# A change to a kernel

A Trainium2 kernel in Tile for eight cores. Each change is traced through the code before it is run; then its result is given, and at the end why.

## The inputs

From the reference program:

~~~python
kernel_name = 'mk_seq_postln_d1_jaxref_r8_30e129'
~~~

The reference program's inputs, by name, type and shape, before any split over the cores:

~~~text
L0_attn_x: bfloat16 [16, 512, 128]
L0_attn_w_qkv: bfloat16 [128, 384]
L0_attn_b_qkv: bfloat16 [384]
L0_attn_w_proj: bfloat16 [128, 128]
L0_attn_b_proj: bfloat16 [128]
L0_ffn_attn_nw: bfloat16 [128]
L0_ffn_attn_nb: bfloat16 [128]
L0_ffn_wg: bfloat16 [128, 8]
L0_ffn_inter_w: bfloat16 [8, 128, 512]
L0_ffn_inter_b: bfloat16 [8, 512]
L0_ffn_output_w: bfloat16 [8, 512, 128]
L0_ffn_output_b: bfloat16 [8, 128]
L0_ffn_res_inter_w: bfloat16 [128, 512]
L0_ffn_res_inter_b: bfloat16 [512]
L0_ffn_res_output_w: bfloat16 [512, 128]
L0_ffn_res_output_b: bfloat16 [128]
L0_ffn_res_coef: bfloat16 [128, 2]
~~~

## The kernel

This version passes the check below.

~~~python
import math
from contextlib import ExitStack, nullcontext
import concourse.tile as tile
from concourse import bass, mybir
from concourse.libnrt import (
    PhysicalAddress,
    get_dma_mask_from_physical,
    logical_to_physical_core_id,
)
F32 = mybir.dt.float32
BF = mybir.dt.bfloat16
F16 = mybir.dt.float16
I32 = mybir.dt.int32
ALU = mybir.AluOpType
AF = mybir.ActivationFunctionType
AX = mybir.AxisListType
NE = 8
NB = 15
ND = NB - NE
SL = NB * 64
CAP = 1024
ISQ = 128.0 ** -0.5
GROUP = [list(range(8))]
def input_shard_spec():
    cores = ("core_a", "core_b", "hbm")
    return {"L0_attn_x": (cores, None, None), "L0_ffn_inter_w": (cores, None, None),
            "L0_ffn_inter_b": (cores, None), "L0_ffn_output_w": (cores, None, None)}
def kernel(tc, ins, outs):
    nc = tc.nc
    V, S, G, PE, SP = nc.vector, nc.scalar, nc.gpsimd, nc.tensor, nc.sync
    out = outs[0]
    x = ins["L0_attn_x"]
    pid = nc.vector.partition_id()
    with ExitStack() as es:
        cp = es.enter_context(tc.tile_pool(name="const", bufs=1))
        wp = es.enter_context(tc.tile_pool(name="work", bufs=2))
        pp = es.enter_context(tc.psum_pool(name="ps", bufs=4))
        def ct(shape, dt, name):
            return cp.tile(shape, dt, name=name)
        def wt(shape, dt, name, bufs=None):
            return wp.tile(shape, dt, name=name)
        def ps(b, shape=(128, 512), dt=F32):
            return pp.tile(list(shape), dt, name=f"ps{b}", bufs=2 if b == "x" else 3)
        cnt_mine = ct([16, NE], F32, "cnt_mine")
        cnt_all = ct([16, 8, NE], F32, "cnt_all")
        recv = ct([128, 8, 2, 512], BF, "recv")
        xb = [ct([128, 4, 128], BF, f"xb{b}") for b in range(2)]
        SP.dma_start(out=xb[0][:], in_=x[0].rearrange("(p j) d -> p j d", j=4))
        wqkv = ct([128, 384], BF, "wqkv")
        S.dma_start(out=wqkv[:], in_=ins["L0_attn_w_qkv"][:, :])
        wpj = ct([128, 128], BF, "wpj")
        S.dma_start(out=wpj[:], in_=ins["L0_attn_w_proj"][:, :])
        bcol = ct([128, 3], BF, "bcol")
        SP.dma_start(out=bcol[:], in_=ins["L0_attn_b_qkv"].rearrange("(c p) -> p c", p=128))
        bprow = ct([1, 128], BF, "bprow")
        S.dma_start(out=bprow[:], in_=ins["L0_attn_b_proj"].rearrange("(o d) -> o d", o=1))
        SP.dma_start(out=xb[1][:], in_=x[1].rearrange("(p j) d -> p j d", j=4))
        ncol = ct([128, 2], BF, "ncol")
        SP.dma_start(out=ncol[:, 0:1], in_=ins["L0_ffn_attn_nw"].rearrange("(p o) -> p o", o=1))
        SP.dma_start(out=ncol[:, 1:2], in_=ins["L0_ffn_attn_nb"].rearrange("(p o) -> p o", o=1))
        w1r = ct([128, 512], BF, "w1r")
        SP.dma_start(out=w1r[:], in_=ins["L0_ffn_inter_w"][0])
        b1 = ct([1, 512], BF, "b1")
        SP.dma_start(out=b1[:], in_=ins["L0_ffn_inter_b"][:, :])
        Wm = ct([128, 1024], BF, "Wm")
        S.dma_start(out=Wm[:, 512:1024].rearrange("p (c m) -> p c m", c=4),
                    in_=ins["L0_ffn_output_w"][0].rearrange("(c p) m -> p c m", p=128))
        W = ct([128, NE, 1024], BF, "W")
        Wf = W[:].rearrange("p e i -> p (e i)")
        wgc = ct([128, 10], BF, "wgc")
        SP.dma_start(out=wgc[:, 0:8], in_=ins["L0_ffn_wg"][:, :])
        SP.dma_start(out=wgc[:, 8:10], in_=ins["L0_ffn_res_coef"][:, :])
        rb1 = ct([1, 512], BF, "rb1")
        SP.dma_start(out=rb1[:], in_=ins["L0_ffn_res_inter_b"].rearrange("(o d) -> o d", o=1))
        rw1r = ct([128, 512], BF, "rw1r")
        SP.dma_start(out=rw1r[:], in_=ins["L0_ffn_res_inter_w"][:, :])
        onesbf = ct([128, 128], BF, "onesbf")
        V.memset(onesbf[:], 1.0)
        identbf = ct([128, 128], BF, "identbf")
        G.affine_select(out=identbf[:], in_=onesbf[:], pattern=[[1, 128]], compare_op=ALU.is_equal,
                        fill=0.0, base=0, channel_multiplier=-1)
        ident32 = ct([128, 128], F32, "ident32")
        V.tensor_copy(ident32[:], identbf[:])
        ident16 = ct([128, 128], F16, "ident16")
        V.tensor_copy(ident16[:], identbf[:])
        ones32 = ct([16, 128], F32, "ones32")
        V.memset(ones32[:], 1.0 / 16.0)
        epsc = ct([128, 3], F32, "epsc")
        V.memset(epsc[:, 0:1], 1e-5)
        V.memset(epsc[:, 1:2], 1e-17)
        V.memset(epsc[:, 2:3], -math.log(2.0))
        avg32 = ct([128, 128], F32, "avg32")
        V.memset(avg32[:], 1.0 / 128.0)
        m64 = ct([128, NE], F32, "m64")
        V.memset(m64[:], -64.0)
        erank = ct([128, NE], F32, "erank")
        G.iota(erank[:], pattern=[[-1, NE]], base=NE, channel_multiplier=0, allow_small_or_imprecise_dtypes=True)
        lstrict = ct([128, 128], BF, "lstrict")
        G.affine_select(out=lstrict[:], in_=onesbf[:], pattern=[[1, 128]], compare_op=ALU.is_gt,
                        fill=0.0, base=0, channel_multiplier=-1)
        lincl = ct([128, 128], BF, "lincl")
        G.affine_select(out=lincl[:], in_=onesbf[:], pattern=[[1, 128]], compare_op=ALU.is_ge,
                        fill=0.0, base=0, channel_multiplier=-1)
        def late_setup():
            G.dma_start(out=rw2[:], in_=ins["L0_ffn_res_output_w"].rearrange("(c p) m -> p c m", p=128))
            G.iota(e64[:], pattern=[[64, NE]], base=0, channel_multiplier=0, allow_small_or_imprecise_dtypes=True)
            G.iota(kend[:], pattern=[[64, ND], [-64, NE]], base=448 - 64, channel_multiplier=0,
                   allow_small_or_imprecise_dtypes=True)
            G.iota(pidx[:], pattern=[[0, 1]], base=0, channel_multiplier=1, allow_small_or_imprecise_dtypes=True)
            G.iota(iota_s[:], pattern=[[1, SL]], base=0, channel_multiplier=0, allow_small_or_imprecise_dtypes=True)
            G.iota(sidx[:], pattern=[[128, 8]], base=0, channel_multiplier=1, allow_small_or_imprecise_dtypes=True)
            G.dma_start(out=rb2[0:1, :], in_=ins["L0_ffn_res_output_b"].rearrange("(o d) -> o d", o=1))
            G.dma_start(out=b2[0:8, :], in_=ins["L0_ffn_output_b"][:, :])
            G.memset(mhalf[:], -0.5)
            G.memset(phalf[:], 0.5)
            G.memset(rtab[:, 0:8], 1.0)
            G.memset(rtab[:, 8:16], 0.0)
        rw1 = ct([128, 512], BF, "rw1")
        rw2 = ct([128, 4, 128], BF, "rw2")
        rb2 = ct([128, 128], BF, "rb2")
        b2 = ct([128, 128], BF, "b2")
        for t in (rb2, b2):
            V.memset(t[:], 0.0)
        iota_s = ct([128, SL], F16, "iota_s")
        sidx = ct([128, 8], F32, "sidx")
        kend = ct([128, ND, NE], F32, "kend")
        e64 = ct([128, NE], F32, "e64")
        pidx = ct([128, 1], F32, "pidx")
        mhalf = ct([128, 8], F32, "mhalf")
        phalf = ct([128, 8], F32, "phalf")
        rtab = ct([16, 16], F32, "rtab")
        ncf = ct([128, 2], F32, "ncf")
        nw, nb = ncf[:, 0:1], ncf[:, 1:2]
        dcol = ct([128, 1], F32, "dcol")
        fa = ct([128, 128], BF, "fa")
        avgbf = ct([1, 128], BF, "avgbf")
        V.memset(avgbf[:], 1.0 / 128)
        mv_all = ct([128, 2, 4, 2], F32, "mv_all")
        L_all = ct([128, 2, 4, 10], F32, "L_all")
        m8_all = ct([128, 2, 4], F32, "m8_all")
        wgf = ct([128, 10], F32, "wgf")
        wgn = ct([128, 10], F32, "wgn")
        lb = ct([128, 10], F32, "lb")
        S.preload_act_table_set("natural_log_exp_and_others")
        wT = ct([128, 3, 128], BF, "wT")
        p0 = ps("x", (128, 3, 128), BF)
        for i in range(3):
            PE.transpose(p0[:, i], wqkv[:, i * 128:(i + 1) * 128], identbf[:])
        V.tensor_copy(wT[:], p0[:])
        p1 = ps("x", (128, 512))
        PE.matmul(p1[:, 0:128], lhsT=wT[:, 0], rhs=wT[:, 1], start=True, stop=True)
        PE.matmul(p1[:, 128:256], lhsT=wT[:, 2], rhs=wpj[:], start=True, stop=True)
        mq16 = ct([128, 128], F16, "mq16")
        wvp16 = ct([128, 128], F16, "wvp16")
        cb = ct([128, 1], F32, "cb")
        cvb = ct([128, 128], F32, "cvb")
        V.tensor_copy(mq16[:], p1[:, 0:128])
        S.copy(wvp16[:], p1[:, 128:256])
        p2 = ps("x", (128, 512))
        PE.matmul(p2[:, 256:257], lhsT=wT[:, 1], rhs=bcol[:, 0:1], start=True, stop=True)
        V.tensor_copy(cb[:], p2[:, 256:257])
        PE.matmul(p2[:, 384:512], lhsT=bcol[:, 2:3].to_broadcast([128, 128]), rhs=wpj[:], start=True, stop=False)
        PE.matmul(p2[:, 384:512], lhsT=onesbf[0:1, :], rhs=bprow[:], start=False, stop=True)
        V.tensor_copy(cvb[:], p2[:, 384:512])
        state = [dict(), dict()]
        def attention(b):
            st = state[b]
            xT = wt([128, 512], F16, "xT")
            pt = ps(b, (128, 512), BF)
            for j in range(4):
                PE.transpose(pt[:, j * 128:(j + 1) * 128], xb[b][:, j], identbf[:])
            V.tensor_copy(xT[:], pt[:])
            g16 = wt([128, 512], F16, "g16")
            pg = ps(b)
            PE.matmul(pg[:], lhsT=mq16[:], rhs=xT[:], start=True, stop=True)
            S.activation(g16[:], pg[:], AF.Identity, bias=cb[:])
            xcv = wt([128, 4, 128], F32, "xcv")
            G.tensor_tensor(xcv[:], xb[b][:], cvb[:].unsqueeze(1).to_broadcast([128, 4, 128]), op=ALU.add)
            nmax = wt([128, 4], BF, "nmax")
            for q in range(4):
                pq = ps(b)
                with tc.issue_after(state[0]["last_pq"].ins) if b else nullcontext():
                    st["last_pq"] = PE.matmul(pq[:], lhsT=g16[:, q * 128:(q + 1) * 128], rhs=xT[:], start=True, stop=True)
                with tc.issue_after(state[0]["last_max"].ins) if b else nullcontext():
                    st["last_max"] = V.tensor_reduce(nmax[:, q:q + 1], pq[:], axis=AX.X, op=ALU.max, negate=True)
            v16 = wt([128, 4, 129], F16, "v16")
            V.memset(v16[:, :, 128:129], 1.0)
            pv = ps(b, (128, 4, 128))
            for k in range(4):
                PE.matmul(pv[:, k], lhsT=xT[:, k * 128:(k + 1) * 128], rhs=wvp16[:], start=True, stop=True)
            S.copy(v16[:, :, 0:128], pv[:])
            pT = wt([128, 4, 512], F16, "pT")
            for k in range(4):
                pk = ps(b)
                PE.matmul(pk[:], lhsT=xT[:, k * 128:(k + 1) * 128], rhs=g16[:], start=True, stop=False)
                for q in range(4):
                    st["last_pk"] = PE.matmul(pk[:, q * 128:(q + 1) * 128], lhsT=nmax[:, q:q + 1].to_broadcast([128, 128]),
                              rhs=identbf[:], start=False, stop=(q == 3))
                st["last_exp"] = S.activation(pT[:, k], pk[:], AF.Exp, scale=ISQ)
            y = wt([128, 4, 128], F32, "y")
            rs = wt([128, 4], F32, "rs")
            bst = wt([128, 4, 6], F32, "bst")
            mv = mv_all[:, b]
            for h in range(2):
                pa = ps(b, (128, 2, 256))
                for i in range(2):
                    j = 2 * h + i
                    for k in range(4):
                        PE.matmul(pa[:, i, 0:129], lhsT=pT[:, k, j * 128:(j + 1) * 128], rhs=v16[:, k],
                                  start=(k == 0), stop=(k == 3))
                V.reciprocal(rs[:, 2 * h:2 * h + 2], pa[:, :, 128])
                for i in range(2):
                    j = 2 * h + i
                    V.scalar_tensor_tensor(y[:, j], pa[:, i, 0:128], rs[:, j:j + 1], xcv[:, j],
                                           op0=ALU.mult, op1=ALU.add)
                    V.bn_stats(bst[:, j], y[:, j])
                    V.bn_aggr(mv[:, j], bst[:, j])
            st.update(y=y, mv=mv)
        def logits(b):
            st = state[b]
            y, mv = st["y"], st["mv"]
            lv = wt([128, 4], F32, "lv")
            rr = wt([128, 4], F32, "rr")
            if b == 0:
                S.activation(lv[:], mv[:, :, 1], AF.Ln, bias=epsc[:, 1:2])
                st["rr_exp"] = S.activation(rr[:], lv[:], AF.Exp, scale=-0.5)
            else:
                G.tensor_scalar(lv[:], mv[:, :, 1], 1e-17, None, op0=ALU.add)
                G.tensor_tensor(rr[:], lv[:], mhalf[:, 0:4], op=ALU.pow)
            py = ps(b, (128, 4, 128))
            yT = wt([128, 512], F32, "yT")
            for h in range(2):
                for j in (2 * h, 2 * h + 1):
                    PE.transpose(py[:, j], y[:, j], ident32[:])
                S.copy(yT[:, h * 256:(h + 1) * 256], py[:, 2 * h:2 * h + 2].rearrange("p j t -> p (j t)"))
            pl = ps(b, (128, 4, 10))
            for j in range(4):
                PE.matmul(pl[:, j], lhsT=yT[:, j * 128:(j + 1) * 128], rhs=wgn[:], start=True, stop=True)
            nm1 = wt([128, 4], F32, "nm1")
            G.tensor_tensor(nm1[:], mv[:, :, 0], rr[:], op=ALU.mult)
            G.tensor_scalar(nm1[:], nm1[:], -1.0, 1.0, op0=ALU.mult, op1=ALU.add)
            z16 = wt([128, 4, 128], BF, "z16")
            for j in (0, 1):
                S.activation(z16[:, j], y[:, j], AF.Identity, bias=nm1[:, j:j + 1], scale=rr[:, j:j + 1])
            for j in (2, 3):
                G.tensor_scalar(z16[:, j], y[:, j], rr[:, j:j + 1], nm1[:, j:j + 1], op0=ALU.mult, op1=ALU.add)
            st.update(z16=z16, rr=rr, pl=pl)
        def transpose_z(b):
            st = state[b]
            pz = ps(b, (128, 512), BF)
            for j in range(4):
                PE.transpose(pz[:, j * 128:(j + 1) * 128], st["z16"][:, j], identbf[:])
            aT16 = wt([128, 512], BF, "aT16")
            S.copy(aT16[:], pz[:])
            st["aT16"] = aT16
        def fold_n():
            V.tensor_copy(ncf[:], ncol[:])
            V.tensor_tensor(dcol[:], nb, nw, op=ALU.subtract)
            V.tensor_scalar(dcol[:], dcol[:], 1.0 / 128, None, op0=ALU.mult)
            V.tensor_scalar(fa[:], identbf[:], nw, dcol[:], op0=ALU.mult, op1=ALU.add)
        def fold_g():
            G.tensor_scalar(wgf[:], wgc[:], nw, None, op0=ALU.mult)
            pw = ps("x", (128, 2, 10))
            with tc.issue_after(state[0]["last_pk"].ins):
                PE.matmul(pw[:, 0], lhsT=avg32[:], rhs=wgf[:], start=True, stop=True)
                PE.matmul(pw[:, 1], lhsT=ncol[:, 1:2].to_broadcast([128, 128]), rhs=wgc[:], start=True, stop=True)
            with tc.issue_after(state[0]["last_max"].ins):
                V.tensor_tensor(wgn[:], wgf[:], pw[:, 0], op=ALU.subtract)
                V.tensor_copy(lb[:], pw[:, 1])
        def fold_w(dst, w, b):
            pf = ps("x")
            PE.matmul(pf[:], lhsT=fa[:], rhs=w, start=True, stop=False)
            PE.matmul(pf[:], lhsT=avgbf[:], rhs=b, start=False, stop=True)
            S.copy(dst, pf[:])
        def routing(b):
            st = state[b]
            L = L_all[:, b]
            with tc.issue_after(state[0]["last_P"].ins) if b else nullcontext():
                V.tensor_tensor(L, st["pl"][:], st["rr"][:].unsqueeze(2).to_broadcast([128, 4, 10]), op=ALU.mult)
                V.tensor_tensor(L, L, lb[:].unsqueeze(1).to_broadcast([128, 4, 10]), op=ALU.add)
            L8 = L[:, :, 0:8]
            m8 = m8_all[:, b]
            V.tensor_reduce(m8, L8, axis=AX.X, op=ALU.max)
            m8b = m8.unsqueeze(2).to_broadcast([128, 4, 8])
            er = erank[:].unsqueeze(1).to_broadcast([128, 4, 8])
            t1 = wt([128, 4, 8], F32, "t1")
            V.tensor_tensor(t1[:], L8, m8b, op=ALU.is_equal)
            V.tensor_tensor(t1[:], t1[:], er, op=ALU.mult)
            ix = wt([128, 4], F32, "ix")
            V.tensor_reduce(ix[:], t1[:], axis=AX.X, op=ALU.max)
            mask = wt([128, 4, 8], BF, "mask")
            V.tensor_tensor(mask[:], er, ix[:].unsqueeze(2).to_broadcast([128, 4, 8]), op=ALU.is_equal)
            pc = ps(b, (128, 5, 8))
            for ji in range(4):
                PE.matmul(pc[:, 4], lhsT=onesbf[:], rhs=mask[:, ji], start=(ji == 0), stop=(ji == 3))
            for jo in range(4):
                for ji in range(4):
                    PE.matmul(pc[:, jo], lhsT=(lincl if ji < jo else lstrict)[:], rhs=mask[:, ji],
                              start=(ji == 0), stop=(ji == 3))
            loc = pc[:, 0:4]
            em = wt([128, 4], F32, "em")
            V.tensor_scalar(em[:], ix[:], -64.0, 512.0, op0=ALU.mult, op1=ALU.add)
            pad = wt([128, NE], I32, "pad")
            V.tensor_scalar(pad[:], pc[:, 4], -1.0, 63.0, op0=ALU.add, op1=ALU.max)
            V.tensor_scalar(pad[:], pad[:], -64, None, op0=ALU.bitwise_and)
            dd = wt([128, NE + 1], F32, "dd")
            V.memset(dd[:, 0:1], 448.0)
            V.tensor_tensor_scan(dd[:, 1:NE + 1], m64[:], pad[:], 448.0, op0=ALU.add, op1=ALU.add)
            bc = lambda t: t.unsqueeze(1).to_broadcast([128, 4, 8])
            t3 = wt([128, 4, 8], F32, "t3")
            V.tensor_tensor(t3[:], mask[:], loc, op=ALU.mult)
            rank = wt([128, 4], F32, "rank")
            V.tensor_reduce(rank[:], t3[:], axis=AX.X, op=ALU.add)
            t2 = wt([128, 4, 8], F32, "t2")
            V.tensor_tensor(t2[:], mask[:], bc(dd[:, 0:NE]), op=ALU.mult)
            dm = wt([128, 4], F32, "dm")
            V.tensor_reduce(dm[:], t2[:], axis=AX.X, op=ALU.add)
            V.tensor_tensor(em[:], em[:], rank[:], op=ALU.add)
            pos = wt([128, 4], F32, "pos")
            V.scalar_tensor_tensor(pos[:], rank[:], 64.0, dm[:], op0=ALU.is_ge, op1=ALU.mult)
            V.tensor_tensor(pos[:], pos[:], em[:], op=ALU.add)
            pos16 = wt([128, 4], F16, "pos16")
            V.tensor_copy(pos16[:], pos[:])
            cmp = wt([128, ND, NE], F32, "cmp")
            V.tensor_tensor(cmp[:], kend[:], dd[:, 1:NE + 1].unsqueeze(1).to_broadcast([128, ND, NE]), op=ALU.is_ge)
            ebs = wt([128, ND], F32, "ebs")
            V.tensor_reduce(ebs[:], cmp[:], axis=AX.X, op=ALU.add)
            ebi = wt([1, 8], I32, "ebi")
            V.tensor_scalar(ebi[:, 0:ND], ebs[0:1, :], 7.0, None, op0=ALU.min)
            wov = wt([128, ND, 1024], BF, "wov")
            for k in range(ND):
                reg = SP.value_load(ebi[0:1, k:k + 1], min_val=0, max_val=7)
                SP.dma_start(out=wov[:, k], in_=Wf[:, bass.ds(reg * 1024, 1024)])
            P = wt([128, 4, SL], BF, "P")
            for j in range(4):
                st["last_P"] = V.tensor_scalar(P[:, j], iota_s[:], pos[:, j:j + 1], None, op0=ALU.is_equal)
            pb = ps(b)
            for j in range(4):
                PE.matmul(pb[:, j * 128:(j + 1) * 128], lhsT=pos16[:, j:j + 1].to_broadcast([128, 128]),
                          rhs=ident16[:], start=True, stop=True)
            posb = wt([128, 512], F16, "posb")
            S.copy(posb[:], pb[:])
            e1 = wt([128, NB], BF, "e1")
            G.tensor_copy(e1[:, 0:8], identbf[:, 0:8])
            G.tensor_scalar(e1[:, 8:NB], ebs[:], 7.0, pidx[:], op0=ALU.min, op1=ALU.is_equal)
            cnt = wt([128, NE], F32, "cnt")
            S.copy(cnt[:], pc[:, 4])
            st.update(mask=mask, cnt=cnt, rank=rank, wov=wov, e1=e1, P=P, posb=posb)
        def gate():
            L = L_all[:].rearrange("p b j e -> p (b j) e")
            mv = mv_all[:].rearrange("p b j t -> p (b j) t")
            m8 = m8_all[:].rearrange("p b j -> p (b j)")
            lv = ct([128, 8], F32, "lv8")
            sd = ct([128, 8], F32, "sd")
            G.tensor_scalar(lv[:], mv[:, :, 1], 0.25, 0.25e-5, op0=ALU.mult, op1=ALU.add)
            G.tensor_tensor(sd[:], lv[:], phalf[:], op=ALU.pow)
            ef = ct([128, 8], F32, "ef")
            G.tensor_scalar(ef[:], mv[:, :, 1], 1e-5 / 4, 1e-10 / 4, op0=ALU.mult, op1=ALU.add)
            sub = ct([128, 8, 10], F32, "sub")
            G.tensor_tensor(sub[:, :, 0:8], L[:, :, 0:8], m8.unsqueeze(2).to_broadcast([128, 8, 8]), op=ALU.subtract)
            m2 = ct([128, 8], F32, "m2")
            den = ct([128, 8, 10], F32, "den")
            gs = ct([128, 2, 8], F32, "gs")
            with tc.issue_after(state[1]["last_P"].ins):
                V.tensor_tensor(m2[:], L[:, :, 8], L[:, :, 9], op=ALU.max)
                V.tensor_tensor(sub[:, :, 8:10], L[:, :, 8:10], m2[:].unsqueeze(2).to_broadcast([128, 8, 2]),
                                op=ALU.subtract)
                with tc.issue_after(state[1]["gelu_set"].ins):
                    S.activation(sub[:], sub[:], AF.Tanh, scale=0.5)
                V.tensor_scalar(den[:], sub[:], -1.0, 1.0, op0=ALU.mult, op1=ALU.add)
                V.reciprocal(den[:], den[:])
                V.scalar_tensor_tensor(sub[:], sub[:], 1.0, den[:], op0=ALU.add, op1=ALU.mult)
                V.tensor_reduce(gs[:, 0], sub[:, :, 0:8], axis=AX.X, op=ALU.add)
                V.tensor_reduce(gs[:, 1], sub[:, :, 8:10], axis=AX.X, op=ALU.add)
                V.reciprocal(gs[:], gs[:])
            g1 = ct([128, 2, 8], F32, "g1")
            G.tensor_tensor(g1[:], gs[:], sd[:].unsqueeze(1).to_broadcast([128, 2, 8]), op=ALU.mult)
            c0 = ct([128, 8], F32, "c0")
            G.tensor_tensor(c0[:], sub[:, :, 8], g1[:, 1], op=ALU.mult)
            c1 = ct([128, 8], F32, "c1")
            G.tensor_tensor(c1[:], sub[:, :, 9], g1[:, 1], op=ALU.mult)
            G.tensor_tensor(c1[:], c1[:], gs[:, 0], op=ALU.mult)
            for b in range(2):
                state[b].update(c0=c0[:, 4 * b:4 * b + 4], c1=c1[:, 4 * b:4 * b + 4], ef=ef[:, 4 * b:4 * b + 4])
        def build_c(b):
            st = state[b]
            C = wt([128, 8, 512], BF, "C")
            for s in range(8):
                eng = G if s in (3, 7) else V
                with tc.issue_after(state[1]["last_P"].ins) if eng is V else nullcontext():
                    eng.tensor_scalar(C[:, s], st["posb"][:], sidx[:, s:s + 1], None, op0=ALU.is_equal)
            st["C"] = C
        def resmlp_in(b):
            st = state[b]
            hr = wt([128, 4, 512], BF, "hr")
            for c in range(4):
                ph = ps("x")
                PE.matmul(ph[:], lhsT=rw1[:, c * 128:(c + 1) * 128], rhs=st["aT16"][:], start=True, stop=True)
                with tc.issue_after(state[1]["gelu_set"].ins):
                    S.activation(hr[:, c], ph[:], AF.Gelu_apprx_tanh)
            st["hr"] = hr
        def resmlp_out(b):
            st = state[b]
            hr = st["hr"]
            pr = ps("x", (128, 4, 128))
            for j in range(4):
                PE.matmul(pr[:, j], lhsT=onesbf[:], rhs=rb2[:], start=True, stop=False)
                for c in range(4):
                    PE.matmul(pr[:, j], lhsT=hr[:, c, j * 128:(j + 1) * 128], rhs=rw2[:, c], start=False, stop=(c == 3))
            t = wt([128, 4, 128], F32, "tmix")
            for j in range(4):
                V.scalar_tensor_tensor(t[:, j], pr[:, j], st["c0"][:, j:j + 1], st["y"][:, j], op0=ALU.mult, op1=ALU.add)
            st["t"] = t
        def experts(b):
            st = state[b]
            P, e1, wov = st["P"], st["e1"], st["wov"]
            xdT = wt([128, SL], BF, "xdT")
            for lo, hi in ((0, 512), (512, SL)):
                px = ps(b)
                for j in range(4):
                    PE.matmul(px[:, 0:hi - lo], lhsT=st["z16"][:, j], rhs=P[:, j, lo:hi], start=(j == 0), stop=(j == 3))
                if lo == 0:
                    S.copy(xdT[:, lo:hi], px[:, 0:hi - lo])
                elif b == 0:
                    S.copy(xdT[:, lo:hi], px[:, 0:hi - lo])
                else:
                    V.tensor_copy(xdT[:, lo:hi], px[:, 0:hi - lo])
            eo = [wt([128, 4, 128], BF, f"eo{g}") for g in range(2)]
            for g, (k0, k1) in enumerate(((0, NE), (NE, NB))):
                n = k1 - k0
                wsrc = W if g == 0 else wov
                eb = e1[:, k0:k1].unsqueeze(2).to_broadcast([128, n, 64])
                hT = wt([128, 4, 512], BF, "hT")
                for c in range(4):
                    ph = ps(b)
                    for i in range(n):
                        PE.matmul(ph[:, i * 64:(i + 1) * 64], lhsT=wsrc[:, i, c * 128:(c + 1) * 128],
                                  rhs=xdT[:, (k0 + i) * 64:(k0 + i + 1) * 64], start=True, stop=True)
                    with tc.issue_after(state[1]["gelu_set"].ins):
                        st["last_gelu"] = S.activation(hT[:, c, 0:n * 64], ph[:, 0:n * 64], AF.Gelu_apprx_tanh)
                po = ps(b)
                PE.matmul(po[:, 0:n * 64].rearrange("p (k s) -> p k s", s=64), lhsT=b2[:], rhs=eb, start=True, stop=False)
                for i in range(n):
                    for c in range(4):
                        PE.matmul(po[:, i * 64:(i + 1) * 64], lhsT=wsrc[:, i, 512 + c * 128:640 + c * 128],
                                  rhs=hT[:, c, i * 64:(i + 1) * 64], start=False, stop=(i == n - 1 and c == 3))
                eoT = wt([128, 512], BF, "eoT")
                if g == 0:
                    V.tensor_copy(eoT[:, 0:n * 64], po[:, 0:n * 64])
                else:
                    S.copy(eoT[:, 0:n * 64], po[:, 0:n * 64])
                pe = ps(b, (128, 4, 128), BF)
                for s in range(4):
                    w_ = min(128, n * 64 - s * 128)
                    PE.transpose(pe[0:w_, s], eoT[:, s * 128:s * 128 + w_], identbf[:])
                if g == 0:
                    V.tensor_copy(eo[0][:], pe[:])
                else:
                    V.tensor_copy(eo[1][:, 0:3], pe[:, 0:3])
                    V.tensor_copy(eo[1][0:64, 3], pe[0:64, 3])
            st["eo"] = eo
        def combine(b, off):
            st = state[b]
            mask, C, eo = st["mask"], st["C"], st["eo"]
            t6 = wt([128, 4, 8], F32, "t6")
            V.tensor_tensor(t6[:], mask[:], off.unsqueeze(1).to_broadcast([128, 4, 8]), op=ALU.mult)
            gl = wt([128, 4], F32, "gl")
            V.tensor_reduce(gl[:], t6[:], axis=AX.X, op=ALU.add)
            V.tensor_tensor(gl[:], gl[:], st["rank"][:], op=ALU.add)
            cm = wt([128, 4], F32, "cm")
            V.scalar_tensor_tensor(cm[:], gl[:], float(CAP), st["c1"], op0=ALU.is_lt, op1=ALU.mult)
            o = wt([128, 4, 128], F32, "o")
            bst = wt([128, 4, 6], F32, "bst2")
            mv = wt([128, 4, 2], F32, "mv2")
            rr = wt([128, 4], F32, "rr2")
            vv = wt([128, 4], F32, "vv2")
            o16 = recv[:, 0, b].rearrange("p (j d) -> p j d", j=4)
            pm = [ps("x" if b == 0 else 0, (128, 2, 128)) for h in range(2)]
            nm = wt([128, 4], F32, "nm2")
            for sl in (range(4), range(4, 8)):
                for j in range(4):
                    for s in sl:
                        n = 128 if s < 7 else 64
                        PE.matmul(pm[j // 2][:, j % 2], lhsT=C[0:n, s, j * 128:(j + 1) * 128], rhs=eo[s // 4][0:n, s % 4],
                                  start=(s == 0 and j % 2 == 0), stop=(s == 7 and j % 2 == 1))
            for h in range(2):
                hs = slice(2 * h, 2 * h + 2)
                for j in (2 * h, 2 * h + 1):
                    V.scalar_tensor_tensor(o[:, j], pm[h][:, j % 2], cm[:, j:j + 1], st["t"][:, j],
                                           op0=ALU.mult, op1=ALU.add)
                    V.bn_stats(bst[:, j], o[:, j])
                    V.bn_aggr(mv[:, j], bst[:, j])
                V.tensor_tensor(vv[:, hs], mv[:, hs, 1], st["ef"][:, hs], op=ALU.add)
                if b == 0:
                    G.tensor_tensor(rr[:, hs], vv[:, hs], mhalf[:, 0:2], op=ALU.pow)
                else:
                    if h == 0:
                        with tc.issue_after(st["last_gelu"].ins):
                            ln_set = S.preload_act_table_set("natural_log_exp_and_others")
                    with tc.issue_after(ln_set.ins):
                        S.activation(vv[:, hs], vv[:, hs], AF.Ln)
                        S.activation(rr[:, hs], vv[:, hs], AF.Exp, scale=-0.5)
                V.tensor_scalar(o16[:, 2 * h], o[:, 2 * h], mv[:, 2 * h, 0:1], rr[:, 2 * h:2 * h + 1],
                                op0=ALU.subtract, op1=ALU.mult)
                j = 2 * h + 1
                V.scalar_tensor_tensor(nm[:, j:j + 1], mv[:, j, 0:1], -1.0, rr[:, j:j + 1], op0=ALU.mult, op1=ALU.mult)
                S.activation(o16[:, j], o[:, j], AF.Identity, bias=nm[:, j:j + 1], scale=rr[:, j:j + 1])
        def send(b, h, cc):
            lo, hi = h * 256, h * 256 + 256
            sem = cc.sems[2 + 2 * b + h]
            for arm in tc.SwitchCoreId([mybir.EngineType.Pool, mybir.EngineType.SP], n=128):
                r = arm.logical % 8
                base = arm.logical - r
                if r == 0:
                    srcs = 0
                    for k in range(1, 8):
                        src = logical_to_physical_core_id(base + k, arm.node_id_4)
                        srcs += get_dma_mask_from_physical(src, int(arm) % 128).bit_count()
                    cc.wait_inc(sem, srcs, acquire=[recv[:, 1:8, b, lo:hi]])
                    SP.dma_start(
                        out=out.rearrange("(r b) (p f) d -> b p r (f d)", b=2, p=128)[b][:, :, lo:hi],
                        in_=recv[:, :, b, lo:hi])
                else:
                    dst = logical_to_physical_core_id(base, arm.node_id_4)
                    pa = PhysicalAddress.from_phys(dst, node_id=arm.node_id_4)
                    cc.remote_dma(recv[:, r, b, lo:hi], recv[:, 0, b, lo:hi], remote_sem=sem, pid=pa.pnc,
                                  routing_id=pa.rid, dma_engine_mask=get_dma_mask_from_physical(int(arm) % 128, dst))
        with tc.collective(replica_groups=GROUP, shared_outs=[cnt_all[:], recv[:], W[:]], sems=6) as cc:
            fold_n()
            attention(0)
            fold_w(Wm[:, 0:512], w1r[:], b1[:])
            inc = cc.remote_dma_broadcast_einops(W[:], Wm[:], remote_sem=cc.sems[1], repeat="R p f -> S p R f")
            cc.wait_inc(cc.sems[1], inc, acquire=[W[:]])
            fold_g()
            logits(0)
            transpose_z(0)
            with tc.high_priority(offset=-150):
                late_setup()
                fold_w(rw1[:], rw1r[:], rb1[:])
            routing(0)
            attention(1)
            with tc.issue_after(state[1]["last_exp"].ins), tc.issue_after(state[0]["rr_exp"].ins):
                state[1]["gelu_set"] = S.preload_act_table_set("gelu_apprx_tanh_and_others")
            logits(1)
            resmlp_in(0)
            transpose_z(1)
            routing(1)
            gate()
            V.tensor_tensor(cnt_mine[:], state[0]["cnt"][0:16, :], state[1]["cnt"][0:16, :], op=ALU.add)
            inc = cc.remote_dma_broadcast_einops(cnt_all[:], cnt_mine[:], remote_sem=cc.sems[0], repeat="R p f -> S p R f")
            cc.wait_inc(cc.sems[0], inc, acquire=[cnt_all[:]])
            experts(0)
            resmlp_out(0)
            build_c(0)
            resmlp_in(1)
            build_c(1)
            experts(1)
            resmlp_out(1)
            sel = wt([16, 8, NE], F32, "sel")
            V.tensor_tensor(sel[:], cnt_all[:], rtab[:, bass.ds(8 - pid, 8)].unsqueeze(2).to_broadcast([16, 8, NE]), op=ALU.mult)
            pre = wt([16, NE], F32, "pre")
            V.tensor_reduce(pre[:], sel[:].rearrange("p r e -> p e r"), axis=AX.X, op=ALU.add)
            pf = ps("x", (128, NE))
            PE.matmul(pf[:], lhsT=ones32[:], rhs=pre[:], start=True, stop=True)
            off0 = wt([128, NE], F32, "off0")
            V.tensor_copy(off0[:], pf[:])
            off1 = wt([128, NE], F32, "off1")
            V.tensor_tensor(off1[:], off0[:], state[0]["cnt"][:], op=ALU.add)
            combine(0, off0[:])
            send(0, 0, cc)
            send(0, 1, cc)
            combine(1, off1[:])
            send(1, 0, cc)
            send(1, 1, cc)
~~~

## The check

Each version is built for the chip and then run in the instruction-level simulator with its race detector on. The run must end, and the outputs must be finite and agree with the reference within bounds. A version can fail by a data race, a semaphore race, a deadlock, NaN or inf, wrong values, a read of memory that it has not written, or a refusal by the build. The simulator fills memory that was never written with NaN and refuses most reads of bytes that still belong to an earlier tile. Tile gives a tile its slot at its first write; tiles of one tag take their slots in the order in which the code first writes them, while other ready work may be reordered; a deadlock over slots is found when the kernel is built.

## Change 1, to the kernel above

~~~diff
--- before.py
+++ after.py
@@ -102,19 +102,20 @@
         G.affine_select(out=lincl[:], in_=onesbf[:], pattern=[[1, 128]], compare_op=ALU.is_ge,
                         fill=0.0, base=0, channel_multiplier=-1)
         def late_setup():
-            G.dma_start(out=rw2[:], in_=ins["L0_ffn_res_output_w"].rearrange("(c p) m -> p c m", p=128))
-            G.iota(e64[:], pattern=[[64, NE]], base=0, channel_multiplier=0, allow_small_or_imprecise_dtypes=True)
-            G.iota(kend[:], pattern=[[64, ND], [-64, NE]], base=448 - 64, channel_multiplier=0,
-                   allow_small_or_imprecise_dtypes=True)
-            G.iota(pidx[:], pattern=[[0, 1]], base=0, channel_multiplier=1, allow_small_or_imprecise_dtypes=True)
-            G.iota(iota_s[:], pattern=[[1, SL]], base=0, channel_multiplier=0, allow_small_or_imprecise_dtypes=True)
-            G.iota(sidx[:], pattern=[[128, 8]], base=0, channel_multiplier=1, allow_small_or_imprecise_dtypes=True)
-            G.dma_start(out=rb2[0:1, :], in_=ins["L0_ffn_res_output_b"].rearrange("(o d) -> o d", o=1))
-            G.dma_start(out=b2[0:8, :], in_=ins["L0_ffn_output_b"][:, :])
-            G.memset(mhalf[:], -0.5)
-            G.memset(phalf[:], 0.5)
-            G.memset(rtab[:, 0:8], 1.0)
-            G.memset(rtab[:, 8:16], 0.0)
+            with tc.issue_after(state[1]["xcv"].ins):
+                G.dma_start(out=rw2[:], in_=ins["L0_ffn_res_output_w"].rearrange("(c p) m -> p c m", p=128))
+                G.iota(e64[:], pattern=[[64, NE]], base=0, channel_multiplier=0, allow_small_or_imprecise_dtypes=True)
+                G.iota(kend[:], pattern=[[64, ND], [-64, NE]], base=448 - 64, channel_multiplier=0,
+                       allow_small_or_imprecise_dtypes=True)
+                G.iota(pidx[:], pattern=[[0, 1]], base=0, channel_multiplier=1, allow_small_or_imprecise_dtypes=True)
+                G.iota(iota_s[:], pattern=[[1, SL]], base=0, channel_multiplier=0, allow_small_or_imprecise_dtypes=True)
+                G.iota(sidx[:], pattern=[[128, 8]], base=0, channel_multiplier=1, allow_small_or_imprecise_dtypes=True)
+                G.dma_start(out=rb2[0:1, :], in_=ins["L0_ffn_res_output_b"].rearrange("(o d) -> o d", o=1))
+                G.dma_start(out=b2[0:8, :], in_=ins["L0_ffn_output_b"][:, :])
+                G.memset(mhalf[:], -0.5)
+                G.memset(phalf[:], 0.5)
+                G.memset(rtab[:, 0:8], 1.0)
+                G.memset(rtab[:, 8:16], 0.0)
         rw1 = ct([128, 512], BF, "rw1")
         rw2 = ct([128, 4, 128], BF, "rw2")
         rb2 = ct([128, 128], BF, "rb2")
@@ -174,8 +175,7 @@
             pg = ps(b)
             PE.matmul(pg[:], lhsT=mq16[:], rhs=xT[:], start=True, stop=True)
             S.activation(g16[:], pg[:], AF.Identity, bias=cb[:])
-            xcv = wt([128, 4, 128], F32, "xcv")
-            G.tensor_tensor(xcv[:], xb[b][:], cvb[:].unsqueeze(1).to_broadcast([128, 4, 128]), op=ALU.add)
+            xcv = st["xcv_t"]
             nmax = wt([128, 4], BF, "nmax")
             for q in range(4):
                 pq = ps(b)
@@ -243,7 +243,7 @@
             for j in (0, 1):
                 S.activation(z16[:, j], y[:, j], AF.Identity, bias=nm1[:, j:j + 1], scale=rr[:, j:j + 1])
             for j in (2, 3):
-                G.tensor_scalar(z16[:, j], y[:, j], rr[:, j:j + 1], nm1[:, j:j + 1], op0=ALU.mult, op1=ALU.add)
+                st["z16_last"] = G.tensor_scalar(z16[:, j], y[:, j], rr[:, j:j + 1], nm1[:, j:j + 1], op0=ALU.mult, op1=ALU.add)
             st.update(z16=z16, rr=rr, pl=pl)
         def transpose_z(b):
             st = state[b]
@@ -254,12 +254,18 @@
             S.copy(aT16[:], pz[:])
             st["aT16"] = aT16
         def fold_n():
-            V.tensor_copy(ncf[:], ncol[:])
-            V.tensor_tensor(dcol[:], nb, nw, op=ALU.subtract)
-            V.tensor_scalar(dcol[:], dcol[:], 1.0 / 128, None, op0=ALU.mult)
-            V.tensor_scalar(fa[:], identbf[:], nw, dcol[:], op0=ALU.mult, op1=ALU.add)
+            G.tensor_copy(ncf[:], ncol[:])
+            G.tensor_tensor(dcol[:], nb, nw, op=ALU.subtract)
+            G.tensor_scalar(dcol[:], dcol[:], 1.0 / 128, None, op0=ALU.mult)
+            fa_ = G.tensor_scalar(fa[:], identbf[:], nw, dcol[:], op0=ALU.mult, op1=ALU.add)
+            with tc.issue_after(fa_.ins):
+                for b in range(2):
+                    state[b]["xcv_t"] = wt([128, 4, 128], F32, "xcv")
+                    state[b]["xcv"] = G.tensor_tensor(state[b]["xcv_t"][:], xb[b][:],
+                                                      cvb[:].unsqueeze(1).to_broadcast([128, 4, 128]), op=ALU.add)
         def fold_g():
-            G.tensor_scalar(wgf[:], wgc[:], nw, None, op0=ALU.mult)
+            with tc.issue_after(state[1]["xcv"].ins):
+                G.tensor_scalar(wgf[:], wgc[:], nw, None, op0=ALU.mult)
             pw = ps("x", (128, 2, 10))
             with tc.issue_after(state[0]["last_pk"].ins):
                 PE.matmul(pw[:, 0], lhsT=avg32[:], rhs=wgf[:], start=True, stop=True)
@@ -352,10 +358,12 @@
             m8 = m8_all[:].rearrange("p b j -> p (b j)")
             lv = ct([128, 8], F32, "lv8")
             sd = ct([128, 8], F32, "sd")
-            G.tensor_scalar(lv[:], mv[:, :, 1], 0.25, 0.25e-5, op0=ALU.mult, op1=ALU.add)
-            G.tensor_tensor(sd[:], lv[:], phalf[:], op=ALU.pow)
+            with tc.issue_after(state[1]["z16_last"].ins):
+                G.tensor_scalar(lv[:], mv[:, :, 1], 0.25, 0.25e-5, op0=ALU.mult, op1=ALU.add)
+                G.tensor_tensor(sd[:], lv[:], phalf[:], op=ALU.pow)
             ef = ct([128, 8], F32, "ef")
-            G.tensor_scalar(ef[:], mv[:, :, 1], 1e-5 / 4, 1e-10 / 4, op0=ALU.mult, op1=ALU.add)
+            with tc.issue_after(state[1]["z16_last"].ins):
+                G.tensor_scalar(ef[:], mv[:, :, 1], 1e-5 / 4, 1e-10 / 4, op0=ALU.mult, op1=ALU.add)
             sub = ct([128, 8, 10], F32, "sub")
             G.tensor_tensor(sub[:, :, 0:8], L[:, :, 0:8], m8.unsqueeze(2).to_broadcast([128, 8, 8]), op=ALU.subtract)
             m2 = ct([128, 8], F32, "m2")
@@ -379,7 +387,7 @@
             G.tensor_tensor(c0[:], sub[:, :, 8], g1[:, 1], op=ALU.mult)
             c1 = ct([128, 8], F32, "c1")
             G.tensor_tensor(c1[:], sub[:, :, 9], g1[:, 1], op=ALU.mult)
-            G.tensor_tensor(c1[:], c1[:], gs[:, 0], op=ALU.mult)
+            state[1]["pool_last"] = G.tensor_tensor(c1[:], c1[:], gs[:, 0], op=ALU.mult)
             for b in range(2):
                 state[b].update(c0=c0[:, 4 * b:4 * b + 4], c1=c1[:, 4 * b:4 * b + 4], ef=ef[:, 4 * b:4 * b + 4])
         def build_c(b):
@@ -387,7 +395,7 @@
             C = wt([128, 8, 512], BF, "C")
             for s in range(8):
                 eng = G if s in (3, 7) else V
-                with tc.issue_after(state[1]["last_P"].ins) if eng is V else nullcontext():
+                with tc.issue_after(state[1]["last_P"].ins if eng is V else state[1]["pool_last"].ins):
                     eng.tensor_scalar(C[:, s], st["posb"][:], sidx[:, s:s + 1], None, op0=ALU.is_equal)
             st["C"] = C
         def resmlp_in(b):
@@ -527,6 +535,7 @@
                                   routing_id=pa.rid, dma_engine_mask=get_dma_mask_from_physical(int(arm) % 128, dst))
         with tc.collective(replica_groups=GROUP, shared_outs=[cnt_all[:], recv[:], W[:]], sems=6) as cc:
             fold_n()
+            late_setup()
             attention(0)
             fold_w(Wm[:, 0:512], w1r[:], b1[:])
             inc = cc.remote_dma_broadcast_einops(W[:], Wm[:], remote_sem=cc.sems[1], repeat="R p f -> S p R f")
@@ -535,7 +544,6 @@
             logits(0)
             transpose_z(0)
             with tc.high_priority(offset=-150):
-                late_setup()
                 fold_w(rw1[:], rw1r[:], rb1[:])
             routing(0)
             attention(1)
~~~

### Trace

1. The diff in order.
 - `late_setup` body: the same twelve Pool instructions, now inside `tc.issue_after(state[1]["xcv"].ins)`. Tiles: rw2, e64, kend, pidx, iota_s, sidx, rb2, b2, mhalf, phalf, rtab.
 - `attention`: the `xcv` tile and its Pool add leave; `xcv = st["xcv_t"]` stays.
 - `logits`: the last Pool `tensor_scalar` into z16 is stored as `st["z16_last"]`.
 - `fold_n`: four instructions move from V to G; a loop writes both `xcv` tiles (tag xcv, pool work, bufs=2).
 - `fold_g`: wgf is put behind the second xcv add.
 - `gate`: lv, sd and ef are put behind `state[1]["z16_last"]`; the last c1 multiply is stored as `state[1]["pool_last"]`.
 - `build_c`: slices 3 and 7 are put behind `pool_last`.
 - Main body: `late_setup()` moves from the `high_priority(offset=-150)` block to just after `fold_n()`.
 - No PSUM tile, collective semaphore or shape changes.

2. Names. Does each handle exist when its line runs? `state = [dict(), dict()]` precedes the call of `fold_n()`. `fold_n` sets `xcv_t` and `xcv` for b=0 and b=1. `late_setup()` comes next and finds `state[1]["xcv"]`; `attention(0)` finds `xcv_t`; `fold_g()` comes later still. `state[1]["z16_last"]` is bound in `logits(1)`: the loop over j in (2, 3) leaves the j=3 handle. `gate()` follows `routing(1)`, later than that. `pool_last` is bound in `gate()`, before `build_c(0)`. The later `st.update(...)` calls add keys and remove none. Every handle is bound.

3. The tiles of `late_setup`. rw2, rb2, b2, iota_s and the rest are const tiles made before the collective block, so the earlier call finds them. rb2 and b2 get `V.memset(t[:], 0.0)` in setup, then the DMAs write rb2[0:1] and b2[0:8]. That write-after-write pair keeps its code order, and Tile orders it with a semaphore. All lie after the new call, as they lay after the old one. No reader meets unwritten bytes.

4. Slots of xcv. Loop trip b=0 writes tile 0 into the first slot; trip b=1 writes tile 1 into the second. Could the second write wait for a release that comes later? Tag xcv has exactly two tiles and two slots, so neither waits. `attention(0)` reads tile 0 in the `scalar_tensor_tensor` for j=0..3, and `attention(1)` reads tile 1. The old code had the same two slots, so space is unchanged. The inputs are xb[0] and xb[1], loaded by SP, and cvb, copied from p2 before `fold_n`. None comes from the attention code, so the early adds need nothing later.

5. Legality on GpSimd. `G.tensor_copy(ncf, ncol)` goes bf16 to fp32 in SBUF. The dcol subtract reads fp32 columns of ncf. `G.tensor_scalar(dcol, dcol, 1.0/128, None, ...)` is fp32 with an immediate. fa takes identbf in bf16, two [128,1] fp32 pointer scalars nw and dcol, and a bf16 output; the z16 instruction has the same operand forms with two column scalars. All twelve relocated and four reassigned instructions touch SBUF only; the Trainium skill's PSUM page bars GpSimd from PSUM, and none has a PSUM operand. The values of fa follow the same formula.

6. Same-engine order in `fold_n`. The chain ncf, dcol, dcol, fa is now Pool after Pool. The Trainium skill's GPSIMD page says that consecutive Pool instructions are no barrier between the Q7 cores: a read of partitions that another core wrote needs a wait. Here input and output always cover 128 partitions, and core k reads only partitions 16k to 16k+15, which it wrote itself. identbf comes from a full-partition `affine_select` on Pool, with the same split. Tile also records each read-after-write as a dependency. The consumer on PE, `fold_w` with `lhsT=fa[:]`, has a tracked cross-engine edge, and the wgf read of nw is tracked too.

7. NoSync edges. Might an edge close a cycle?
 - fa_ → xcv(0), xcv(1): both need cvb and xb only.
 - xcv(1) → the late_setup instructions, and xcv(1) → wgf: forward in code.
 - z16_last(1) → lv, sd, ef: forward; z16(1) needs rr, nm1 and y, none from `gate`.
 - pool_last → C slices: pool_last needs gs on V, which stands behind `last_P` of state 1 and the Tanh behind `gelu_set`. `last_P` needs pos and iota_s. gelu_set stands behind `last_exp` of state 1 and `rr_exp` of state 0. None of these needs C, which `combine` reads first.
 Every edge points from an earlier traced line to a later one, as do the data edges, so tracing order itself is a legal schedule.

8. Slot waits against those edges. C has two tiles for two slots. lv in `logits` takes two tiles; the one in `gate` is named lv8 and lies in the const pool. The PSUM tag x keeps its sequence: p0, p1, p2, pf, pw, pf, then the resmlp tiles. Moving `late_setup` out of the low-priority block leaves `fold_w(rw1...)` there, and `late_setup` has no PSUM tile. No new wait on a slot appears.

9. Can a NoSync edge stand where data needs a semaphore? xcv(1) and wgf share no bytes; z16_last writes z16 while lv8 reads mv; pool_last writes c1 while C reads posb and sidx. Each real dependency (posb from S, sidx from Pool, mv from V) has its own tracked edge. The removed `nullcontext()` carried no wait.

10. Pool and the collectives. `remote_dma_broadcast_einops(W...)` is traced after `late_setup`, outside every issue_after block. Pool work put ahead of it needs local loads, cvb and V memsets, and no peer, so no cross-core wait can circle. `send`, sems and acquire lists are untouched.

11. Forecast. The riskiest new access is the Pool-written fa and early xcv, read by PE and V. It is closed by the tracked dependencies, and by two slots for two tiles. The relocated constants are written in code before their first readers, and every new edge runs forward. No fault remains; the version is expected to pass.

Verdict before the run: it passes the check (chance of passing: 91 in 100).

### Result

The version passed the check.

## Why change 1 passed

A near version read memory that it had not written, or went out of bounds:

~~~text
concourse.bass_interp.WorkerFailure: Worker process crashed during simulation: 3 (exit code 1), 5 (exit code 1), 8 (exit code 1)
Worker 3 raised RuntimeError: Attempt to read data for sbuf tensor kend_169 (id: 40) accessed memory that's uninitialized
(The other workers' errors are in this exception's `raised`, and on stderr.)
~~~

From that version to this one:

~~~diff
--- before.py
+++ after.py
@@ -176,7 +176,5 @@
             PE.matmul(pg[:], lhsT=mq16[:], rhs=xT[:], start=True, stop=True)
             S.activation(g16[:], pg[:], AF.Identity, bias=cb[:])
-            xcv = wt([128, 4, 128], F32, "xcv")
-            with tc.issue_after(state[0]["fa"].ins):
-                st["xcv"] = G.tensor_tensor(xcv[:], xb[b][:], cvb[:].unsqueeze(1).to_broadcast([128, 4, 128]), op=ALU.add)
+            xcv = st["xcv_t"]
             nmax = wt([128, 4], BF, "nmax")
             for q in range(4):
@@ -260,7 +258,12 @@
             G.tensor_tensor(dcol[:], nb, nw, op=ALU.subtract)
             G.tensor_scalar(dcol[:], dcol[:], 1.0 / 128, None, op0=ALU.mult)
-            state[0]["fa"] = G.tensor_scalar(fa[:], identbf[:], nw, dcol[:], op0=ALU.mult, op1=ALU.add)
+            fa_ = G.tensor_scalar(fa[:], identbf[:], nw, dcol[:], op0=ALU.mult, op1=ALU.add)
+            with tc.issue_after(fa_.ins):
+                for b in range(2):
+                    state[b]["xcv_t"] = wt([128, 4, 128], F32, "xcv")
+                    state[b]["xcv"] = G.tensor_tensor(state[b]["xcv_t"][:], xb[b][:],
+                                                      cvb[:].unsqueeze(1).to_broadcast([128, 4, 128]), op=ALU.add)
         def fold_g():
-            with tc.issue_after(state[0]["fa"].ins):
+            with tc.issue_after(state[1]["xcv"].ins):
                 G.tensor_scalar(wgf[:], wgc[:], nw, None, op0=ALU.mult)
             pw = ps("x", (128, 2, 10))
@@ -533,4 +536,5 @@
         with tc.collective(replica_groups=GROUP, shared_outs=[cnt_all[:], recv[:], W[:]], sems=6) as cc:
             fold_n()
+            late_setup()
             attention(0)
             fold_w(Wm[:, 0:512], w1r[:], b1[:])
@@ -544,6 +548,4 @@
             routing(0)
             attention(1)
-            with tc.high_priority(offset=200):
-                late_setup()
             with tc.issue_after(state[1]["last_exp"].ins), tc.issue_after(state[0]["rr_exp"].ins):
                 state[1]["gelu_set"] = S.preload_act_table_set("gelu_apprx_tanh_and_others")
~~~

The riskiest spot is where `late_setup()` is called relative to the first readers of what it writes. `routing(0)` reads kend in `V.tensor_tensor(cmp[:], kend[:], ...)`, iota_s in the P compares and pidx in e1. Tile builds its dependencies from accesses in traced order, so a write traced after its reader gives that reader nothing to wait for.

In this version the call stands right after `fold_n()`, ahead of `routing(0)`, so the `G.iota(kend[:], ...)` is a tracked write before the read. That placement needs `state[1]["xcv"]` to exist by then. The loop in `fold_n` supplies it, since both xcv adds are issued there and two tiles fill the two slots of tag xcv.

In the near version `state[1]["xcv"]` was bound only inside `attention(1)`, so `late_setup()` was called after it, under `tc.high_priority(offset=200)`, and hence after `routing(0)`. Priority does not turn a later write into an earlier one for the dependency tracker. The message names exactly that tile: `kend_169` "accessed memory that's uninitialized". The rule comes from the code's order plus the message.

The trace in hindsight. The forecast was right. Steps 2 and 3 decided it: step 2 established that `state[1]["xcv"]` is bound in `fold_n` before `late_setup()`, and step 3 that kend, pidx and iota_s are written in code before `routing(0)` reads them.

Steps 5 and 8 are inexact. Step 5 says that all twelve relocated instructions touch SBUF only; three of them are `G.dma_start` loads, which read DRAM, and the z16 instruction it cites takes y in fp32 where fa takes identbf in bf16. None of them has a PSUM operand, so its conclusion stands. Step 8 gives an incomplete list of the tag x sequence, "p0, p1, p2, pf, pw, pf, then the resmlp tiles". The later pf for off0 and the two pm tiles of `combine(0, ...)` also use `ps("x", ...)`; none is touched by the change, so the conclusion stands.

The pass settles, for the simulator, the doubts in steps 4, 7 and 8 about slot waits and cycles. The Pool ordering of step 6 on a chip is not run.

To carry over. When a block of constant setup is moved to satisfy an `issue_after` handle, check that its call is still traced before the first reader of each tile it writes; raising its priority does not replace that order.
